# A change to a kernel

A Trainium2 kernel in Tile for eight cores. Each change is traced through the code before it is run; then its result is given, and at the end why.

## The inputs

From the reference program:

~~~python
kernel_name = 'mk_seq_postln_d1_jaxref_r4_dea2df'
~~~

The reference program's inputs, by name, type and shape, before any split over the cores:

~~~text
L0_attn_x: bfloat16 [4, 1024, 256]
L0_attn_norm1_w: bfloat16 [256]
L0_attn_Wx: bfloat16 [256, 256]
L0_attn_Wy: bfloat16 [256, 256]
L0_attn_conv_w: bfloat16 [4, 256]
L0_attn_conv_b: bfloat16 [256]
L0_attn_Wi: bfloat16 [256, 256]
L0_attn_Wa: bfloat16 [256, 256]
L0_attn_lam: bfloat16 [256]
L0_attn_Wo: bfloat16 [256, 256]
L0_attn_norm2_w: bfloat16 [256]
L0_attn_Wg: bfloat16 [256, 1024]
L0_attn_Wu: bfloat16 [256, 1024]
L0_attn_Wd: bfloat16 [1024, 256]
L0_ffn_W1: bfloat16 [256, 1024]
L0_ffn_b1: bfloat16 [1024]
L0_ffn_W2: bfloat16 [1024, 256]
L0_ffn_b2: bfloat16 [256]
~~~

## The kernel

This version passes the check below. Lines that stand in the diff are not repeated here, as marked.

~~~python
import concourse.bass as bass
import concourse.tile as tile
from concourse import mybir
from concourse.masks import make_identity
F32 = mybir.dt.float32
BF = mybir.dt.bfloat16
ALU = mybir.AluOpType
ACT = mybir.ActivationFunctionType
AX = mybir.AxisListType
# ... lines 10 to 15 stand in the diff
class K:
    pass
def kernel(tc, ins, outs):
    nc = tc.nc
    with (
        tc.tile_pool(name="cst", bufs=1) as cst,
# ... lines 22 to 79 stand in the diff
    ones1 = cst.tile([1, 128], BF, name="ones1")
# ... lines 81 to 222 stand in the diff
        V.tensor_copy(out=k.snd[:, 0:2], in_=hl[:, :, 255])
        inc = cc.remote_dma_broadcast_einops(recv[c][:], k.snd[:], remote_sem=cc.sems[c], repeat="R p f -> S p R f")
# ... lines 225 to 395 stand in the diff
~~~

## The check

Each version is built for the chip and then run in the instruction-level simulator with its race detector on. The run must end, and the outputs must be finite and agree with the reference within bounds. A version can fail by a data race, a semaphore race, a deadlock, NaN or inf, wrong values, a read of memory that it has not written, or a refusal by the build. The simulator fills memory that was never written with NaN and refuses most reads of bytes that still belong to an earlier tile. Tile gives a tile its slot at its first write; tiles of one tag take their slots in the order in which the code first writes them, while other ready work may be reordered; a deadlock over slots is found when the kernel is built.

## Change 1, to the kernel above

~~~diff
--- before.py
+++ after.py
@@ -10,6 +10,7 @@
 ENG = mybir.EngineType
 EPS_RMS = 1e-6
 EPS_LN = 1e-5
+NWARM = 9
 GROUPS = [list(range(8))]
 def input_shard_spec():
     return {"L0_attn_x": (("core_a", "core_b"), None, None)}
@@ -22,58 +23,67 @@
         tc.tile_pool(name="sb", bufs=2) as sb,
         tc.tile_pool(name="ps", bufs=1, space=bass.MemoryType.PSUM) as ps,
     ):
-        recv = [cst.tile([128, 8, 4], F32, name=f"recv{c}") for c in range(2)]
+        recv = [cst.tile([128, 8, 6], F32, name=f"recv{c}") for c in range(2)]
         outg = [cst.tile([128, 8, 256], BF, name=f"outg{t}") for t in range(4)]
         with tc.collective(
             replica_groups=GROUPS,
             shared_outs=[r[:] for r in recv] + [o[:] for o in outg],
             sems=6,
         ) as cc:
-            with tc.manual_schedule(engines={ENG.PE, ENG.Activation, ENG.Pool, ENG.SP}):
+            with tc.manual_schedule(engines={ENG.PE, ENG.Activation, ENG.Pool, ENG.SP, ENG.DVE}):
                 body(tc, nc, ins, outs, cst, sb, ps, cc, recv, outg)
 def body(tc, nc, ins, outs, cst, sb, ps, cc, recv, outg):
     V, S, G, T = nc.vector, nc.scalar, nc.gpsimd, nc.tensor
     out = outs[0]
     x = ins["L0_attn_x"]
+    xh = cst.tile([36, 2, 256], BF, name="xh")
+    V.memset(xh[:].bitcast(F32), 0.0)
     xall = cst.tile([128, 8, 256], BF, name="xall")
     xv = x[0].rearrange("(n p) d -> p n d", p=128)
     nc.sync.dma_start(out=xall[:, 0:4, :], in_=xv[:, 0:4, :])
-    vec = cst.tile([24, 128], BF, name="vec")
-    nc.scalar.dma_start(out=vec[4:6, :], in_=ins["L0_attn_lam"].rearrange("(k p) -> k p", p=128))
-    nc.scalar.dma_start(out=vec[0:2, :], in_=ins["L0_attn_norm1_w"].rearrange("(k p) -> k p", p=128))
-    G.dma_start(out=vec[8:16, :], in_=ins["L0_attn_conv_w"].rearrange("t (k p) -> (t k) p", p=128))
-    G.dma_start(out=vec[2:4, :], in_=ins["L0_attn_conv_b"].rearrange("(k p) -> k p", p=128))
-    G.dma_start(out=vec[6:8, :], in_=ins["L0_attn_norm2_w"].rearrange("(k p) -> k p", p=128))
-    G.dma_start(out=vec[16:24, :], in_=ins["L0_ffn_b1"].rearrange("(k p) -> k p", p=128))
-    b2row = cst.tile([1, 256], BF, name="b2row")
+    veca = cst.tile([14, 128], BF, name="veca")
+    vecb = cst.tile([10, 128], BF, name="vecb")
+    def load_vec(eng, t, r0, nm):
+        eng.dma_start(out=t, in_=ins[nm].rearrange("(k p) -> k p", p=128))
+    load_vec(nc.scalar, veca[0:2, :], 0, "L0_attn_norm1_w")
+    load_vec(nc.scalar, veca[4:6, :], 0, "L0_attn_lam")
+    load_vec(nc.scalar, veca[2:4, :], 0, "L0_attn_conv_b")
+    nc.sync.dma_start(out=veca[6:14, :], in_=ins["L0_attn_conv_w"].rearrange("t (k p) -> (t k) p", p=128))
+    G.dma_start(out=xh[32:36, :, :], in_=x[0].rearrange("(s r) d -> r s d", r=256)[252:256, 1:3, :])
+    G.dma_start(out=xh[0:4, 1, :], in_=x[0].rearrange("(s r) d -> s r d", r=256)[0, 252:256, :])
     W = {}
-    def load_w(key, name, eng):
+    def load_w(key, name):
         w = ins[name]
         t = cst.tile([128, w.shape[0] // 128, w.shape[1]], BF, name="w_" + key)
-        eng.dma_start(out=t[:], in_=w.rearrange("(k p) n -> p k n", p=128))
+        nc.sync.dma_start(out=t[:], in_=w.rearrange("(k p) n -> p k n", p=128))
         W[key] = t
-    xh = cst.tile([6, 2, 256], BF, name="xh")
-    load_w("x", "L0_attn_Wx", nc.sync)
-    xs_ = x[0].rearrange("(s r) d -> s r d", r=256)
-    nc.sync.dma_start(out=xh[3:6, :, :], in_=x[0].rearrange("(s r) d -> r s d", r=256)[253:256, 1:3, :])
-    nc.sync.dma_start(out=xh[0:3, 1, :], in_=xs_[0, 253:256, :])
-    load_w("a", "L0_attn_Wa", nc.sync)
-    load_w("i", "L0_attn_Wi", nc.sync)
-    load_w("y", "L0_attn_Wy", nc.sync)
+    load_w("x", "L0_attn_Wx")
     nc.sync.dma_start(out=xall[:, 4:8, :], in_=xv[:, 4:8, :])
-    load_w("o", "L0_attn_Wo", nc.sync)
-    load_w("g", "L0_attn_Wg", nc.sync)
-    load_w("u", "L0_attn_Wu", nc.sync)
-    load_w("d", "L0_attn_Wd", nc.sync)
-    load_w("1", "L0_ffn_W1", nc.sync)
-    load_w("2", "L0_ffn_W2", nc.sync)
+    load_w("y", "L0_attn_Wy")
+    load_w("a", "L0_attn_Wa")
+    load_w("i", "L0_attn_Wi")
+    load_w("o", "L0_attn_Wo")
+    load_w("g", "L0_attn_Wg")
+    load_w("u", "L0_attn_Wu")
+    load_vec(nc.sync, vecb[0:2, :], 0, "L0_attn_norm2_w")
+    load_vec(nc.sync, vecb[2:10, :], 0, "L0_ffn_b1")
+    b2row = cst.tile([1, 256], BF, name="b2row")
     nc.sync.dma_start(out=b2row[:], in_=ins["L0_ffn_b2"].rearrange("(o n) -> o n", o=1))
+    load_w("d", "L0_attn_Wd")
+    load_w("1", "L0_ffn_W1")
+    load_w("2", "L0_ffn_W2")
+    S.preload_act_table(ACT.Sqrt)
     pid = nc.partition_id()
     half = pid % 2
+    pair = pid // 2
     zero = cst.tile([128, 512], BF, name="zero")
-    V.memset(zero[:], 0.0)
+    V.memset(zero[:].bitcast(F32), 0.0)
     nhalf = cst.tile([128, 2], F32, name="nhalf")
     V.memset(nhalf[:], -0.5)
+    epsr = cst.tile([128, 1], F32, name="epsr")
+    V.memset(epsr[:], EPS_RMS)
+    ms1 = [cst.tile([128, 3], F32, name=f"ms1{c}") for c in range(2)]
+    V.memset(ms1[0][:], 1.0)
     hsel = cst.tile([128, 2], F32, name="hsel")
     V.memset(hsel[:, 0:1], 0.0)
     V.memset(hsel[:, 1:2], 1.0)
@@ -81,142 +91,157 @@
     V.memset(ones1[:], 1.0)
     ident = cst.tile([128, 128], BF, name="ident")
     make_identity(nc, ident[:])
-    G.memset(xh[0:3, 0, :], 0.0)
+    ident2 = cst.tile([128, 128], BF, name="ident2")
+    V.tensor_scalar(out=ident2[:], in0=ident[:], scalar1=2.0, scalar2=None, op0=ALU.mult)
     hf = cst.tile([128, 1], F32, name="hf")
     V.tensor_copy(out=hf[:], in_=hsel[:, bass.ds(half, 1)])
-    def mm_tile(nm):
-        return ps.tile([128, 2, 256], F32, name=nm, tag="mm", bufs=4)
+    def mm_tile(nm, shape=(128, 2, 256)):
+        return ps.tile(list(shape), F32, name=nm, tag="mm", bufs=4)
     def tok_tile(nm):
         return ps.tile([128, 2, 256], F32, name=nm, tag="tok", bufs=2)
-    def tp_tile(nm):
-        return ps.tile([128, 2, 256], BF, name=nm, tag="tp", bufs=2)
-    warm = mm_tile("warm")
-    for i in range(9):
+    def tp_tile(nm, w=256):
+        return ps.tile([128, 2, w], BF, name=nm, tag="tp", bufs=2)
+    warm = tok_tile("warm")
+    for i in range(NWARM):
         T.matmul(warm[:].rearrange("p a b -> p (a b)"), lhsT=zero[:, 0:128], rhs=zero[:], start=True, stop=True)
-    vps = ps.tile([128, 24], BF, name="vps", tag="tp", bufs=2)
-    T.transpose(vps[:], vec[:], ident[0:24, 0:24])
-    vf = cst.tile([128, 24], F32, name="vf")
-    V.tensor_copy(out=vf[:], in_=vps[:])
-    n1w, cb, lam, n2w, b1 = vf[:, 0:2], vf[:, 2:4], vf[:, 4:6], vf[:, 6:8], vf[:, 16:24]
-    spl = cst.tile([128, 2], F32, name="spl")
-    S.activation(out=spl[:], in_=lam, func=ACT.Softplus)
-    sp4 = cst.tile([128, 2], F32, name="sp4")
-    V.tensor_scalar(out=sp4[:], in0=spl[:], scalar1=-4.0, scalar2=None, op0=ALU.mult)
-    sp4b = cst.tile([128, 2], F32, name="sp4b")
-    V.tensor_scalar(out=sp4b[:], in0=spl[:], scalar1=-1024.0, scalar2=None, op0=ALU.mult)
-    def rstd_of(ms, eps, shape, nm):
-        ve = sb.tile(shape, F32, name="ve" + nm)
-        r = sb.tile(shape, F32, name="rs" + nm)
-        G.tensor_scalar(out=ve[:], in0=ms, scalar1=eps, scalar2=None, op0=ALU.add)
-        G.tensor_tensor(out=r[:], in0=ve[:], in1=nhalf[0 : shape[0], 0 : shape[1]], op=ALU.pow)
-        return r
     C = [K(), K()]
-    def front_a(c):
-        k = C[c]
-        k.xt = [xall[:, bass.ds(half * 2 + (4 * c + n), 1), :].rearrange("p a b -> p (a b)") for n in range(2)]
-        ms = sb.tile([128, 2], F32, name="ms1")
+    for c in range(2):
+        C[c].xt = [xall[:, bass.ds(half * 2 + (4 * c + n), 1), :].rearrange("p a b -> p (a b)") for n in range(2)]
+    def stats(c):
+        k = C[c]
         junk = sb.tile([128, 2, 256], BF, name="junk")
+        junkh = sb.tile([36, 256], BF, name="junkh")
         V.tensor_tensor_reduce(out=junk[:, 0, :], in0=k.xt[0], in1=k.xt[0], scale=1.0 / 256, scalar=0.0,
-                               op0=ALU.mult, op1=ALU.add, accum_out=ms[:, 0:1])
-        S.activation(out=junk[:, 1, :], in_=k.xt[1], func=ACT.Square, scale=1.0 / 16, accum_out=ms[:, 1:2])
-        r = rstd_of(ms[:], EPS_RMS, [128, 2], "1")
-        xn = sb.tile([128, 2, 256], BF, name="xn")
-        tp = tp_tile("tp1")
-        for n in range(2):
-            V.tensor_scalar(out=xn[:, n, :], in0=k.xt[n], scalar1=r[:, n : n + 1], scalar2=None, op0=ALU.mult)
-        for n in range(2):
+                               op0=ALU.mult, op1=ALU.add, accum_out=ms1[c][:, 0:1])
+        S.activation(out=junk[:, 1, :], in_=k.xt[1], func=ACT.Square, scale=1.0 / 16, accum_out=ms1[c][:, 1:2])
+        if c == 0:
+            k.xhv = xh[:, bass.ds(half, 1), :].rearrange("p a b -> p (a b)")
+            V.tensor_tensor_reduce(out=junkh[:], in0=k.xhv, in1=k.xhv, scale=1.0 / 256, scalar=0.0,
+                                   op0=ALU.mult, op1=ALU.add, accum_out=ms1[c][0:36, 2:3])
+    xnh = cst.tile([36, 256], BF, name="xnh")
+    def rstd1(c):
+        k = C[c]
+        w = 3 - c
+        sd = sb.tile([128, 3], F32, name="sd")
+        S.activation(out=sd[:, 0:w], in_=ms1[c][:, 0:w], func=ACT.Sqrt, bias=epsr[:])
+        k.r1 = sb.tile([128, 3], F32, name="rs1")
+        V.reciprocal(out=k.r1[:, 0:w], in_=sd[:, 0:w])
+        k.xn = sb.tile([128, 2, 256], BF, name="xn")
+        for n in range(2):
+            V.tensor_scalar(out=k.xn[:, n, :], in0=k.xt[n], scalar1=k.r1[:, n : n + 1], scalar2=None, op0=ALU.mult)
+        if c == 0:
+            V.tensor_scalar(out=xnh[:], in0=k.xhv, scalar1=k.r1[0:36, 2:3], scalar2=None, op0=ALU.mult)
+    def tp1(c):
+        k = C[c]
+        k.tp = tp_tile("tp1", 260)
+        b = 32 * c
+        for kk in range(2):
+            fs = slice(kk * 128, kk * 128 + 128)
+            for n in range(2):
+                T.transpose(k.tp[:, kk, 4 + n * 128 : 4 + n * 128 + 128], k.xn[:, n, fs], ident[:])
+            T.transpose(k.tp[:, kk, 0:4], xnh[b : b + 4, fs], ident[b : b + 4, b : b + 4])
+    def vecs_a():
+        vps = ps.tile([128, 14], BF, name="vpsa", tag="tp", bufs=2)
+        T.transpose(vps[:], veca[:], ident[0:14, 0:14])
+        vf = cst.tile([128, 14], F32, name="vfa")
+        V.tensor_copy(out=vf[:], in_=vps[:])
+        return vf
+    def tT(c):
+        k = C[c]
+        k.tT = sb.tile([128, 2, 260], BF, name="tT")
+        V.tensor_scalar(out=k.tT[:, 0, 0:260], in0=k.tp[:, 0, :], scalar1=n1w[:, 0:1], scalar2=None, op0=ALU.mult)
+        if c == 0:
+            S.activation(out=k.tT[:, 1, :], in_=k.tp[:, 1, :], func=ACT.Copy, scale=n1w[:, 1:2])
+        else:
+            V.tensor_scalar(out=k.tT[:, 1, :], in0=k.tp[:, 1, :], scalar1=n1w[:, 1:2], scalar2=None, op0=ALU.mult)
+    def wx(c):
+        k = C[c]
+        k.xps = []
+        for e in range(2):
+            p = mm_tile("xps", (128, 260))
             for kk in range(2):
-                T.transpose(tp[:, kk, n * 128 : n * 128 + 128], xn[:, n, kk * 128 : kk * 128 + 128], ident[:])
-        k.tT = sb.tile([128, 2, 256], BF, name="tT")
-        V.tensor_scalar(out=k.tT[:, 0, :], in0=tp[:, 0, :], scalar1=n1w[:, 0:1], scalar2=None, op0=ALU.mult)
-        S.activation(out=k.tT[:, 1, :], in_=tp[:, 1, :], func=ACT.Copy, scale=n1w[:, 1:2])
-    def halo():
-        xhv = xh[:, bass.ds(half, 1), :].rearrange("p a b -> p (a b)")
-        ms = sb.tile([6, 1], F32, name="msh")
-        junk = sb.tile([6, 256], BF, name="junkh")
-        V.tensor_tensor_reduce(out=junk[:], in0=xhv, in1=xhv, scale=1.0 / 256, scalar=0.0,
-                               op0=ALU.mult, op1=ALU.add, accum_out=ms[:])
-        r = rstd_of(ms[:], EPS_RMS, [6, 1], "h")
-        xn = sb.tile([6, 256], BF, name="xnh")
-        V.tensor_scalar(out=xn[:], in0=xhv, scalar1=r[:], scalar2=None, op0=ALU.mult)
-        tp = ps.tile([128, 2, 8], BF, name="tph", tag="tp", bufs=2)
-        for kk in range(2):
-            T.transpose(tp[:, kk, 0:6], xn[:, kk * 128 : kk * 128 + 128], ident[0:6, 0:6])
-        tTh = sb.tile([128, 2, 6], BF, name="tTh")
-        for kk in range(2):
-            V.tensor_scalar(out=tTh[:, kk, :], in0=tp[:, kk, 0:6], scalar1=n1w[:, kk : kk + 1], scalar2=None, op0=ALU.mult)
-        xp = ps.tile([128, 2, 6], F32, name="xph", tag="tok", bufs=2)
-        for e in range(2):
-            for kk in range(2):
-                T.matmul(xp[:, e, :], lhsT=W["x"][:, kk, e * 128 : e * 128 + 128], rhs=tTh[:, kk, :], start=kk == 0, stop=kk == 1)
-        for c in range(2):
-            C[c].xb = cst.tile([128, 2, 259], BF, name=f"xb{c}")
-            V.tensor_copy(out=C[c].xb[:, :, 0:3], in_=xp[:, :, 3 * c : 3 * c + 3])
+                T.matmul(p[:], lhsT=W["x"][:, kk, e * 128 : e * 128 + 128], rhs=k.tT[:, kk, :], start=kk == 0, stop=kk == 1)
+            k.xps.append(p)
+    def xb(c):
+        k = C[c]
+        k.xb = sb.tile([128, 2, 260], BF, name="xb")
+        if c == 0:
+            S.activation(out=k.xb[:, 0, :], in_=k.xps[0][:], func=ACT.Copy)
+        else:
+            V.tensor_copy(out=k.xb[:, 0, :], in_=k.xps[0][:])
+        V.tensor_copy(out=k.xb[:, 1, :], in_=k.xps[1][:])
+    def conv(c):
+        k = C[c]
+        k.cps = mm_tile("cps")
+        for e in range(2):
+            for t in range(4):
+                T.matmul(k.cps[:, e, :], lhsT=dg[:, t * 2 + e, :], rhs=k.xb[:, e, t + 1 : t + 257], start=t == 0, stop=t == 3)
     def proj(w, rhs, nm):
         p = mm_tile(nm)
         for e in range(2):
             for kk in range(2):
-                T.matmul(p[:, e, :], lhsT=W[w][:, kk, e * 128 : e * 128 + 128], rhs=rhs[:, kk, :], start=kk == 0, stop=kk == 1)
+                T.matmul(p[:, e, :], lhsT=W[w][:, kk, e * 128 : e * 128 + 128], rhs=rhs(kk), start=kk == 0, stop=kk == 1)
         return p
-    def front_x(c):
-        k = C[c]
-        p = proj("x", k.tT, "xps")
-        S.activation(out=k.xb[:, :, 3:259], in_=p[:], func=ACT.Copy)
-    def front_conv(c):
-        k = C[c]
-        p = mm_tile("cps")
-        for e in range(2):
-            for t in range(4):
-                T.matmul(p[:, e, :], lhsT=dg[:, t * 2 + e, :], rhs=k.xb[:, e, t : t + 256], start=t == 0, stop=t == 3)
+    main = slice(4, 260)
+    def y_mm(c):
+        k = C[c]
+        k.yp = proj("y", lambda kk: k.tT[:, kk, main], "yp")
+    def xc_(c):
+        k = C[c]
         k.xc = sb.tile([128, 2, 256], BF, name="xc")
-        V.tensor_scalar(out=k.xc[:, 0, :], in0=p[:, 0, :], scalar1=cb[:, 0:1], scalar2=None, op0=ALU.add)
-        S.activation(out=k.xc[:, 1, :], in_=p[:, 1, :], func=ACT.Identity, bias=cb[:, 1:2])
+        for e in range(2):
+            if c == 0:
+                V.tensor_scalar(out=k.xc[:, e, :], in0=k.cps[:, e, :], scalar1=cb[:, e : e + 1], scalar2=None, op0=ALU.add)
+            else:
+                S.activation(out=k.xc[:, e, :], in_=k.cps[:, e, :], func=ACT.Identity, bias=cb[:, e : e + 1])
     def gates_mm(c):
         k = C[c]
-        k.zr = proj("a", k.xc, "zr")
-        k.zi = proj("i", k.xc, "zi")
-    def y_mm(c):
-        k = C[c]
-        yp = proj("y", k.tT, "yp")
+        k.zr = proj("a", lambda kk: k.xc[:, kk, :], "zr")
+        k.zi = proj("i", lambda kk: k.xc[:, kk, :], "zi")
+    def y_evac0():
+        k = C[0]
         k.y = sb.tile([128, 2, 256], BF, name="y")
-        S.activation(out=k.y[:], in_=yp[:], func=ACT.Copy)
+        V.tensor_copy(out=k.y[:], in_=k.yp[:])
         y2 = sb.tile([128, 2, 256], BF, name="y2")
         G.tensor_tensor(out=y2[:], in0=k.y[:], in1=k.y[:], op=ALU.mult)
         G.tensor_scalar(out=y2[:], in0=y2[:], scalar1=0.044715, scalar2=1.0, op0=ALU.mult, op1=ALU.add)
         k.q = sb.tile([128, 2, 256], BF, name="q")
         G.tensor_tensor(out=k.q[:], in0=y2[:], in1=k.y[:], op=ALU.mult)
-    def gates1(c):
-        k = C[c]
-        tr = sb.tile([128, 2, 256], F32, name="tr")
-        S.activation(out=tr[:], in_=k.zr[:], func=ACT.Tanh, scale=0.5)
-        ti = sb.tile([128, 2, 256], BF, name="ti")
-        S.activation(out=ti[:], in_=k.zi[:], func=ACT.Tanh, scale=0.5)
+    def act_gates(c):
+        k = C[c]
+        k.tr = sb.tile([128, 2, 256], F32, name="tr")
+        k.ti = sb.tile([128, 2, 256], BF, name="ti")
         k.a = sb.tile([128, 2, 256], F32, name="a")
-        for e in range(2):
-            S.activation(out=k.a[:, e, :], in_=tr[:, e, :], func=ACT.Exp, scale=sp4[:, e : e + 1], bias=sp4[:, e : e + 1])
-        sq = sb.tile([128, 2, 256], F32, name="sq")
-        S.activation(out=sq[:], in_=k.a[:], func=ACT.Square)
+        if c == 0:
+            S.activation(out=k.tr[:], in_=k.zr[:], func=ACT.Tanh, scale=0.5)
+        else:
+            sm = sb.tile([128, 2], F32, name="sm")
+            for e in range(2):
+                S.activation(out=k.tr[:, e, :], in_=k.zr[:, e, :], func=ACT.Tanh, scale=0.5, accum_out=sm[:, e : e + 1])
+        for e in range(2):
+            S.activation(out=k.a[:, e, :], in_=k.tr[:, e, :], func=ACT.Exp, scale=sp4[:, e : e + 1], bias=sp4[:, e : e + 1])
+        S.activation(out=k.ti[:], in_=k.zi[:], func=ACT.Tanh, scale=0.5)
+        if c == 1:
+            for e in range(2):
+                S.activation(out=k.snd[:, 4 + e : 5 + e], in_=sm[:, e : e + 1], func=ACT.Exp, scale=sp4[:, e : e + 1], bias=sp4b[:, e : e + 1])
+    def dve_m(c):
+        k = C[c]
         k.m = sb.tile([128, 2, 256], F32, name="m")
-        V.tensor_scalar(out=k.m[:], in0=sq[:], scalar1=1.0, scalar2=-1e-12, op0=ALU.subtract, op1=ALU.min)
+        for e in range(2):
+            V.scalar_tensor_tensor(out=k.m[:, e, :], in0=k.a[:, e, :], scalar=-1.0, in1=k.a[:, e, :], op0=ALU.mult, op1=ALU.mult)
+        V.tensor_scalar(out=k.m[:], in0=k.m[:], scalar1=1.0, scalar2=1e-12, op0=ALU.add, op1=ALU.max)
+    def dve_u(c):
+        k = C[c]
         k.u = sb.tile([128, 2, 256], BF, name="u")
-        V.scalar_tensor_tensor(out=k.u[:], in0=ti[:], scalar=1.0, in1=k.xc[:], op0=ALU.add, op1=ALU.mult)
-        sm = sb.tile([128, 2], F32, name="sm")
-        V.tensor_reduce(out=sm[:], in_=tr[:], axis=AX.X, op=ALU.add)
-        k.snd = cst.tile([128, 4], F32, name=f"snd{c}")
-        for e in range(2):
-            S.activation(out=k.snd[:, 2 + e : 3 + e], in_=sm[:, e : e + 1], func=ACT.Exp, scale=sp4[:, e : e + 1], bias=sp4b[:, e : e + 1])
-    def ygelu(c):
-        k = C[c]
-        th = sb.tile([128, 2, 256], BF, name="th")
-        S.activation(out=th[:], in_=k.q[:], func=ACT.Tanh, scale=0.7978845608028654)
-        k.w = sb.tile([128, 2, 256], BF, name="wy")
-        V.scalar_tensor_tensor(out=k.w[:], in0=th[:], scalar=1.0, in1=k.y[:], op0=ALU.add, op1=ALU.mult)
-    def gates2(c):
-        k = C[c]
-        s = sb.tile([128, 2, 256], BF, name="s")
-        S.activation(out=s[:], in_=k.m[:], func=ACT.Sqrt, scale=-0.25)
+        V.scalar_tensor_tensor(out=k.u[:], in0=k.ti[:], scalar=1.0, in1=k.xc[:], op0=ALU.add, op1=ALU.mult)
+    def act_sqrt(c):
+        k = C[c]
+        k.s = sb.tile([128, 2, 256], BF, name="s")
+        S.activation(out=k.s[:], in_=k.m[:], func=ACT.Sqrt, scale=0.25)
+    def bscan(c):
+        k = C[c]
         k.b = sb.tile([128, 2, 256], BF, name="b")
-        V.tensor_tensor(out=k.b[:], in0=s[:], in1=k.u[:], op=ALU.mult)
+        V.tensor_tensor(out=k.b[:], in0=k.s[:], in1=k.u[:], op=ALU.mult)
         hl = sb.tile([128, 2, 256], F32, name="hl")
         for e in range(2):
             V.tensor_tensor_scan(out=hl[:, e, :], data0=k.a[:, e, :], data1=k.b[:, e, :], initial=0.0, op0=ALU.mult, op1=ALU.add)
@@ -225,171 +250,257 @@
         cc.wait_inc(cc.sems[c], inc, acquire=[recv[c][:]])
     def carry(c):
         k = C[c]
-        pr = sb.tile([128, 2, 4], F32, name="pr")
-        V.tensor_copy(out=pr[:], in_=recv[c][:].rearrange("p (b h) f -> p b h f", h=2)[:, bass.ds(pid // 2, 1), :, :].rearrange("p a h f -> p (a h) f"))
-        LA, PA, LB, PB = pr[:, 0, 0:2], pr[:, 0, 2:4], pr[:, 1, 0:2], pr[:, 1, 2:4]
+        rv = recv[c][:].rearrange("p (b h) f -> p b (h f)", h=2)[:, bass.ds(pair, 1), :].rearrange("p a f -> p (a f)")
         k.carry = sb.tile([128, 2], F32, name="carry")
         if c == 0:
-            V.tensor_scalar(out=k.carry[:], in0=LA, scalar1=hf[:], scalar2=None, op0=ALU.mult)
-            k.cA = cst.tile([128, 2], F32, name="cA")
-            V.tensor_tensor(out=k.cA[:], in0=LA, in1=PB, op=ALU.mult)
-            V.tensor_tensor(out=k.cA[:], in0=k.cA[:], in1=LB, op=ALU.add)
+            V.tensor_scalar(out=k.carry[:], in0=rv[:, 0:2], scalar1=hf[:], scalar2=None, op0=ALU.mult)
         else:
-            cA = C[0].cA
+            pr = sb.tile([128, 12], F32, name="pr")
+            V.tensor_copy(out=pr[:], in_=rv)
+            LA, PA, HB = pr[:, 0:2], pr[:, 4:6], pr[:, 8:10]
             d = sb.tile([128, 2], F32, name="dcar")
-            V.tensor_tensor(out=d[:], in0=PA, in1=cA[:], op=ALU.mult)
+            V.tensor_tensor(out=d[:], in0=PA, in1=HB, op=ALU.mult)
             V.tensor_tensor(out=d[:], in0=d[:], in1=LA, op=ALU.add)
-            V.tensor_tensor(out=d[:], in0=d[:], in1=cA[:], op=ALU.subtract)
-            V.scalar_tensor_tensor(out=k.carry[:], in0=d[:], scalar=hf[:], in1=cA[:], op0=ALU.mult, op1=ALU.add)
-    def rescan(c):
-        k = C[c]
-        hs = sb.tile([128, 2, 256], F32, name="hs")
-        k.hy = sb.tile([128, 2, 256], BF, name="hy")
-        for n in range(2):
-            sl = slice(n * 128, n * 128 + 128)
-            for e in range(2):
-                init = k.carry[:, e : e + 1] if n == 0 else hs[:, e, 127:128]
-                V.tensor_tensor_scan(out=hs[:, e, sl], data0=k.a[:, e, sl], data1=k.b[:, e, sl], initial=init, op0=ALU.mult, op1=ALU.add)
-            V.scalar_tensor_tensor(out=k.hy[:, :, sl], in0=hs[:, :, sl], scalar=0.5, in1=k.w[:, :, sl], op0=ALU.mult, op1=ALU.mult)
-    def wo(c):
-        k = C[c]
-        p = tok_tile("wop")
-        ms = sb.tile([128, 2], F32, name="ms2")
-        k.r0 = sb.tile([128, 2, 256], F32, name="r0")
-        un = sb.tile([128, 2, 256], BF, name="un")
-        for n in range(2):
-            T.matmul(p[:, n, :], lhsT=ident[:], rhs=k.xt[n], start=True, stop=False)
-            for kk in range(2):
-                T.matmul(p[:, n, :], lhsT=k.hy[:, kk, n * 128 : n * 128 + 128], rhs=W["o"][:, kk, :], start=False, stop=kk == 1)
-        for n in range(2):
-            junk = sb.tile([128, 256], BF, name="junk2")
-            S.activation(out=junk[:], in_=p[:, n, :], func=ACT.Square, scale=1.0 / 16, accum_out=ms[:, n : n + 1])
-        r = rstd_of(ms[:], EPS_RMS, [128, 2], "2")
-        for n in range(2):
-            V.tensor_scalar(out=un[:, n, :], in0=p[:, n, :], scalar1=r[:, n : n + 1], scalar2=None, op0=ALU.mult)
-        for n in range(2):
-            V.tensor_tensor(out=k.r0[:, n, :], in0=p[:, n, :], in1=k.xt[n], op=ALU.add)
-        tp = tp_tile("tp2")
-        for n in range(2):
-            for kk in range(2):
-                T.transpose(tp[:, kk, n * 128 : n * 128 + 128], un[:, n, kk * 128 : kk * 128 + 128], ident[:])
+            V.tensor_tensor(out=d[:], in0=d[:], in1=HB, op=ALU.subtract)
+            V.scalar_tensor_tensor(out=k.carry[:], in0=d[:], scalar=hf[:], in1=HB, op0=ALU.mult, op1=ALU.add)
+    def th0():
+        k = C[0]
+        k.th = sb.tile([128, 2, 256], BF, name="th")
+        S.activation(out=k.th[:], in_=k.q[:], func=ACT.Tanh, scale=0.7978845608028654)
+    def w0():
+        k = C[0]
+        k.w = sb.tile([128, 2, 256], BF, name="wy")
+        V.scalar_tensor_tensor(out=k.w[:], in0=k.th[:], scalar=1.0, in1=k.y[:], op0=ALU.add, op1=ALU.mult)
+    def yg1():
+        k = C[1]
+        k.w = sb.tile([128, 2, 256], BF, name="wy")
+        S.activation(out=k.w[:], in_=k.yp[:], func=ACT.Gelu_apprx_tanh)
+    def rescan(c, n):
+        k = C[c]
+        if n == 0:
+            k.hs = sb.tile([128, 2, 256], F32, name="hs")
+            k.hy = sb.tile([128, 2, 256], BF, name="hy")
+        sl = slice(n * 128, n * 128 + 128)
+        for e in range(2):
+            init = k.carry[:, e : e + 1] if n == 0 else k.hs[:, e, 127:128]
+            V.tensor_tensor_scan(out=k.hs[:, e, sl], data0=k.a[:, e, sl], data1=k.b[:, e, sl], initial=init, op0=ALU.mult, op1=ALU.add)
+        if c == 0:
+            V.scalar_tensor_tensor(out=k.hy[:, :, sl], in0=k.hs[:, :, sl], scalar=0.5, in1=k.w[:, :, sl], op0=ALU.mult, op1=ALU.mult)
+        else:
+            V.tensor_tensor(out=k.hy[:, :, sl], in0=k.hs[:, :, sl], in1=k.w[:, :, sl], op=ALU.mult)
+    def hfin0():
+        V.tensor_copy(out=C[1].snd[:, 2:4], in_=C[0].hs[:, :, 255])
+    def rstd_of(ms, eps, w, nm):
+        ve = sb.tile([128, w], F32, name="ve" + nm)
+        r = sb.tile([128, w], F32, name="rs" + nm)
+        G.tensor_scalar(out=ve[:], in0=ms, scalar1=eps, scalar2=None, op0=ALU.add)
+        G.tensor_tensor(out=r[:], in0=ve[:], in1=nhalf[:, 0:w], op=ALU.pow)
+        return r
+    def wo(c, n):
+        k = C[c]
+        if n == 0:
+            k.h1 = tok_tile("h1")
+            k.ms2 = sb.tile([128, 2], F32, name="ms2")
+        p = k.h1
+        T.matmul(p[:, n, :], lhsT=ident[:], rhs=k.xt[n], start=True, stop=False)
+        for kk in range(2):
+            T.matmul(p[:, n, :], lhsT=k.hy[:, kk, n * 128 : n * 128 + 128], rhs=W["o"][:, kk, :], start=False, stop=kk == 1)
+        junk = sb.tile([128, 256], BF, name="junk2")
+        S.activation(out=junk[:], in_=p[:, n, :], func=ACT.Square, scale=1.0 / 16, accum_out=k.ms2[:, n : n + 1])
+    def un(c):
+        k = C[c]
+        r = rstd_of(k.ms2[:], EPS_RMS, 2, "2")
+        k.un = sb.tile([128, 2, 256], BF, name="un")
+        V.tensor_scalar(out=k.un[:, 0, :], in0=k.h1[:, 0, :], scalar1=r[:, 0:1], scalar2=None, op0=ALU.mult)
+        S.activation(out=k.un[:, 1, :], in_=k.h1[:, 1, :], func=ACT.Copy, scale=r[:, 1:2])
+    def uT(c):
+        k = C[c]
+        tp = tp_tile("tp2", 256)
+        for kk in range(2):
+            for n in range(2):
+                T.transpose(tp[:, kk, n * 128 : n * 128 + 128], k.un[:, n, kk * 128 : kk * 128 + 128], ident[:])
         k.uT = sb.tile([128, 2, 256], BF, name="uT")
         V.tensor_scalar(out=k.uT[:, 0, :], in0=tp[:, 0, :], scalar1=n2w[:, 0:1], scalar2=None, op0=ALU.mult)
         S.activation(out=k.uT[:, 1, :], in_=tp[:, 1, :], func=ACT.Copy, scale=n2w[:, 1:2])
-    def gu(c):
-        k = C[c]
-        k.act = sb.tile([128, 8, 256], BF, name="act")
-        for jj in range(4):
-            g = mm_tile("gp")
+    def gu(c, jj):
+        k = C[c]
+        if jj == 0:
+            k.act = sb.tile([128, 8, 256], BF, name="act")
+        g = mm_tile("gp")
+        u = mm_tile("up")
+        for wt, p in (("g", g), ("u", u)):
             for j in range(2):
                 J = (jj * 2 + j) * 128
                 for kk in range(2):
-                    T.matmul(g[:, j, :], lhsT=W["g"][:, kk, J : J + 128], rhs=k.uT[:, kk, :], start=kk == 0, stop=kk == 1)
-            u = mm_tile("up")
-            for j in range(2):
-                J = (jj * 2 + j) * 128
-                for kk in range(2):
-                    T.matmul(u[:, j, :], lhsT=W["u"][:, kk, J : J + 128], rhs=k.uT[:, kk, :], start=kk == 0, stop=kk == 1)
-            gg = sb.tile([128, 2, 256], BF, name="gg", bufs=3)
-            S.activation(out=gg[:], in_=g[:], func=ACT.Gelu_apprx_tanh)
-            V.tensor_tensor(out=k.act[:, jj * 2 : jj * 2 + 2, :], in0=u[:], in1=gg[:], op=ALU.mult)
+                    T.matmul(p[:, j, :], lhsT=W[wt][:, kk, J : J + 128], rhs=k.uT[:, kk, :], start=kk == 0, stop=kk == 1)
+        gg = sb.tile([128, 2, 256], BF, name="gg", bufs=3)
+        S.activation(out=gg[:], in_=g[:], func=ACT.Gelu_apprx_tanh)
+        V.tensor_tensor(out=k.act[:, jj * 2 : jj * 2 + 2, :], in0=u[:], in1=gg[:], op=ALU.mult)
+    def down(c):
+        k = C[c]
+        k.r1p = tok_tile("r1p")
+        for n in range(2):
+            T.matmul(k.r1p[:, n, :], lhsT=ident2[:], rhs=k.xt[n], start=True, stop=False)
+            for kk in range(2):
+                T.matmul(k.r1p[:, n, :], lhsT=k.hy[:, kk, n * 128 : n * 128 + 128], rhs=W["o"][:, kk, :], start=False, stop=False)
+            for j in range(8):
+                T.matmul(k.r1p[:, n, :], lhsT=k.act[:, j, n * 128 : n * 128 + 128], rhs=W["d"][:, j, :], start=False, stop=j == 7)
     def ln_stats(src, n, mv):
         st = sb.tile([128, 6], F32, name="st")
         V.bn_stats(out=st[:], in_=src)
         V.bn_aggr(out=mv[:, n, :], in_=st[:])
-    def down(c):
-        k = C[c]
-        p = tok_tile("dp")
-        r1 = sb.tile([128, 2, 256], F32, name="r1")
+    def ln1(c):
+        k = C[c]
         mv = sb.tile([128, 2, 2], F32, name="mv")
         k.x1 = sb.tile([128, 2, 256], BF, name="x1")
         for n in range(2):
-            for j in range(8):
-                T.matmul(p[:, n, :], lhsT=k.act[:, j, n * 128 : n * 128 + 128], rhs=W["d"][:, j, :], start=j == 0, stop=j == 7)
-        for n in range(2):
-            V.tensor_tensor(out=r1[:, n, :], in0=p[:, n, :], in1=k.r0[:, n, :], op=ALU.add)
-            ln_stats(r1[:, n, :], n, mv)
-        r = rstd_of(mv[:, :, 1], EPS_LN, [128, 2], "3")
-        for n in range(2):
-            V.tensor_scalar(out=k.x1[:, n, :], in0=r1[:, n, :], scalar1=mv[:, n, 0:1], scalar2=r[:, n : n + 1], op0=ALU.subtract, op1=ALU.mult)
+            ln_stats(k.r1p[:, n, :], n, mv)
+        r = rstd_of(mv[:, :, 1], EPS_LN, 2, "3")
+        for n in range(2):
+            V.tensor_scalar(out=k.x1[:, n, :], in0=k.r1p[:, n, :], scalar1=mv[:, n, 0:1], scalar2=r[:, n : n + 1], op0=ALU.subtract, op1=ALU.mult)
     def x1T(c):
         k = C[c]
-        tp = tp_tile("tp3")
-        for n in range(2):
-            for kk in range(2):
+        tp = tp_tile("tp3", 256)
+        for kk in range(2):
+            for n in range(2):
                 T.transpose(tp[:, kk, n * 128 : n * 128 + 128], k.x1[:, n, kk * 128 : kk * 128 + 128], ident[:])
         k.x1T = sb.tile([128, 2, 256], BF, name="x1T")
-        V.tensor_copy(out=k.x1T[:], in_=tp[:])
-    def w1(c):
-        k = C[c]
-        k.h = sb.tile([128, 8, 256], BF, name="h")
-        for jj in range(4):
-            p = mm_tile("hp")
-            for j in range(2):
-                J = (jj * 2 + j) * 128
-                for kk in range(2):
-                    T.matmul(p[:, j, :], lhsT=W["1"][:, kk, J : J + 128], rhs=k.x1T[:, kk, :], start=kk == 0, stop=kk == 1)
-            a, b = jj * 2, jj * 2 + 1
-            S.activation(out=k.h[:, a, :], in_=p[:, 0, :], func=ACT.Relu, bias=b1[:, a : a + 1])
-            V.tensor_scalar(out=k.h[:, b, :], in0=p[:, 1, :], scalar1=b1[:, b : b + 1], scalar2=0.0, op0=ALU.add, op1=ALU.max)
+        V.tensor_copy(out=k.x1T[:, 0, :], in_=tp[:, 0, :])
+        S.activation(out=k.x1T[:, 1, :], in_=tp[:, 1, :], func=ACT.Copy)
+    def w1(c, jj):
+        k = C[c]
+        if jj == 0:
+            k.h = sb.tile([128, 8, 256], BF, name="h")
+        p = mm_tile("hp")
+        for j in range(2):
+            J = (jj * 2 + j) * 128
+            for kk in range(2):
+                T.matmul(p[:, j, :], lhsT=W["1"][:, kk, J : J + 128], rhs=k.x1T[:, kk, :], start=kk == 0, stop=kk == 1)
+        a, b = jj * 2, jj * 2 + 1
+        S.activation(out=k.h[:, a, :], in_=p[:, 0, :], func=ACT.Relu, bias=b1[:, a : a + 1])
+        V.tensor_scalar(out=k.h[:, b, :], in0=p[:, 1, :], scalar1=b1[:, b : b + 1], scalar2=0.0, op0=ALU.add, op1=ALU.max)
     def w2(c):
         k = C[c]
         p = tok_tile("op")
-        mv = sb.tile([128, 2, 2], F32, name="mv2")
+        k.op = p
         for n in range(2):
             T.matmul(p[:, n, :], lhsT=ident[:], rhs=k.x1[:, n, :], start=True, stop=False)
             T.matmul(p[:, n, :], lhsT=ones1[:], rhs=b2row[:], start=False, stop=False)
             for j in range(8):
                 T.matmul(p[:, n, :], lhsT=k.h[:, j, n * 128 : n * 128 + 128], rhs=W["2"][:, j, :], start=False, stop=j == 7)
+    def ln2(c):
+        k = C[c]
+        mv = sb.tile([128, 2, 2], F32, name="mv2")
+        rr = []
+        for n in range(2):
+            ln_stats(k.op[:, n, :], n, mv)
         for n in range(2):
             t = 2 * c + n
-            ln_stats(p[:, n, :], n, mv)
-            r = rstd_of(mv[:, n, 1:2], EPS_LN, [128, 1], "4")
-            o = sb.tile([128, 256], BF, name="o")
-            V.tensor_scalar(out=o[:], in0=p[:, n, :], scalar1=mv[:, n, 0:1], scalar2=r[:], op0=ALU.subtract, op1=ALU.mult)
+            r = rstd_of(mv[:, n, 1:2], EPS_LN, 1, "4")
+            o = sb.tile([128, 256], BF, name="o", bufs=4)
+            V.tensor_scalar(out=o[:], in0=k.op[:, n, :], scalar1=mv[:, n, 0:1], scalar2=r[:], op0=ALU.subtract, op1=ALU.mult)
             inc = cc.remote_dma_broadcast_einops(outg[t][:], o[:], remote_sem=cc.sems[2 + t], repeat="R p f -> S p R f")
             cc.wait_inc(cc.sems[2 + t], inc, acquire=[outg[t][:]])
             ov = out.rearrange("b (c h n p) d -> c n p b h d", c=2, h=2, n=2)[c, n]
             og = outg[t][:].rearrange("p (b h) d -> p b h d", h=2)
             for h in range(2):
                 nc.sync.dma_start(out=ov[:, :, h, :], in_=og[:, :, h, :])
-    front_a(0)
-    halo()
-    front_x(0)
+    for c in range(2):
+        C[c].snd = cst.tile([128, 6], F32, name=f"snd{c}")
+        V.memset(C[c].snd[:], 0.0)
+    stats(0)
+    vfa = vecs_a()
+    n1w, cb, lam = vfa[:, 0:2], vfa[:, 2:4], vfa[:, 4:6]
+    rstd1(0)
     dg = cst.tile([128, 8, 128], BF, name="dg")
     G.tensor_tensor(
         out=dg[:],
         in0=ident[:].unsqueeze(1).broadcast_to([128, 8, 128]),
-        in1=vf[:, 8:16].unsqueeze(2).broadcast_to([128, 8, 128]),
+        in1=vfa[:, 6:14].unsqueeze(2).broadcast_to([128, 8, 128]),
         op=ALU.mult,
     )
-    front_conv(0)
+    tp1(0)
+    tT(0)
+    stats(1)
+    wx(0)
+    xb(0)
+    y_mm(0)
+    rstd1(1)
+    spl = cst.tile([128, 2], F32, name="spl")
+    S.activation(out=spl[:], in_=lam, func=ACT.Softplus)
+    S.preload_act_table(ACT.Exp)
+    conv(0)
+    xc_(0)
+    tp1(1)
+    y_evac0()
+    sp4 = cst.tile([128, 2], F32, name="sp4")
+    V.tensor_scalar(out=sp4[:], in0=spl[:], scalar1=-4.0, scalar2=None, op0=ALU.mult)
+    sp4b = cst.tile([128, 2], F32, name="sp4b")
+    V.tensor_scalar(out=sp4b[:], in0=spl[:], scalar1=-1024.0, scalar2=None, op0=ALU.mult)
     gates_mm(0)
-    front_a(1)
-    gates1(0)
-    front_x(1)
-    front_conv(1)
-    y_mm(0)
+    tT(1)
+    act_gates(0)
+    wx(1)
+    dve_m(0)
+    xb(1)
+    dve_u(0)
+    act_sqrt(0)
+    bscan(0)
+    conv(1)
+    xc_(1)
     gates_mm(1)
-    ygelu(0)
-    gates2(0)
     y_mm(1)
-    gates1(1)
-    ygelu(1)
+    th0()
+    act_gates(1)
+    w0()
     carry(0)
-    rescan(0)
-    wo(0)
-    gates2(1)
-    gu(0)
+    rescan(0, 0)
+    rescan(0, 1)
+    hfin0()
+    wo(0, 0)
+    wo(0, 1)
+    dve_m(1)
+    dve_u(1)
+    vpsb = ps.tile([128, 10], BF, name="vpsb", tag="tp", bufs=2)
+    T.transpose(vpsb[:], vecb[:], ident[0:10, 0:10])
+    vfb = cst.tile([128, 10], F32, name="vfb")
+    V.tensor_copy(out=vfb[:], in_=vpsb[:])
+    n2w, b1 = vfb[:, 0:2], vfb[:, 2:10]
+    act_sqrt(1)
+    un(0)
+    uT(0)
+    bscan(1)
+    yg1()
+    gu(0, 0)
+    gu(0, 1)
     carry(1)
-    rescan(1)
+    rescan(1, 0)
+    gu(0, 2)
+    rescan(1, 1)
+    gu(0, 3)
+    wo(1, 0)
+    wo(1, 1)
     down(0)
-    wo(1)
-    gu(1)
+    un(1)
+    uT(1)
+    ln1(0)
+    gu(1, 0)
+    gu(1, 1)
+    gu(1, 2)
     x1T(0)
-    w1(0)
+    gu(1, 3)
+    w1(0, 0)
+    w1(0, 1)
+    w1(0, 2)
+    w1(0, 3)
     down(1)
+    ln1(1)
     w2(0)
+    ln2(0)
     x1T(1)
-    w1(1)
+    w1(1, 0)
+    w1(1, 1)
+    w1(1, 2)
+    w1(1, 3)
     w2(1)
+    ln2(1)
~~~

### Trace

1. Hunks in order.
- `NWARM = 9` is a new constant.
- `recv` goes from 4 to 6 columns, and DVE joins the manually ordered engines.
- `vec` splits into `veca` [14,128] and `vecb` [10,128]. `xh` becomes [36,2,256] with its halos at partitions 0 and 32. Loads are reordered and `preload_act_table` is added.
- New constants: `epsr`, `ms1`, `ident2`.
- PSUM tags stay `mm` x4, `tok` x2, `tp` x2. `warm` moves to `tok`.
- The front end is split into stages. The halo is folded into 260-wide `tp1`, `tT`, `xps` and `xb`.
- `snd` becomes [128,6]. `carry` uses a true state H, written by `hfin0`.
- `r0`/`r1` in SBUF give way to `r1p` accumulated in PSUM. The call order is new.

2. Halo data. `V.memset(xh[:].bitcast(F32), 0.0)` covers 36 rows x 2 x 128 words, the whole tile. Rows 32:36 then get s=1,2, and rows 0:4 of column 1 get s=0. A core's segment is s = half + 2c, from `half * 2 + (4 * c + n)` in 128-token blocks.
- c=0, half 0 needs zeros and finds the memset. c=0, half 1 needs s=0 and finds it.
- c=1 needs s=1+half and finds `xh[32:36, half]`.

Both DMAs follow the memset in the code, and Tile orders that write after write. The rows are written.

3. Does `rstd1(0)` read unwritten statistics? Width is 3 - 0 = 3. `V.memset(ms1[0][:], 1.0)` fills all 128 rows, then columns 0 and 1 and rows 0:36 of column 2 are overwritten. For c=1 the width is 2, and columns 0 and 1 are both written by `stats(1)`. A zero halo row gives sqrt(1e-6) = 1e-3 and reciprocal 1000, and 0 x 1000 = 0. No NaN arises.

4. Halo transposes. `T.transpose(k.tp[:, kk, 0:4], xnh[b : b + 4, fs], ident[b : b + 4, b : b + 4])` uses b = 0 or 32. Both operands start at the same legal row group, and the output is 128 x 4. The Trainium skill's PSUM page says that 2-byte transposes write paired slots. Starts are at bytes 0 and 520 (halo) and 8, 264, 528, 784 (body), all multiples of 4, with even counts. `vpsa` (14) and `vpsb` (10) are even too. Each pair fills its own aligned word.
Could a write from row tile 32 meet a full-array write in the same bank? The tensor page lets matmuls overlap on distinct row groups. The full transpose occupies all four groups, so it shares group 1 with the small one. No two small transposes on different row groups go into one `tp1` tile. This closes.

5. Convolution indices. Token i sits in column 4+i, and `k.xb[:, e, t + 1 : t + 257]` reads column i+t+1, which is token i+t-3. Before, token i sat at 3+i and the read was i+t, the same token. The last read is t=3, columns 4 to 259, inside 260. `xps` is 260 fp32 = 1040 bytes, inside a bank.

6. Vector rows. `veca`: norm1 0:2, conv_b 2:4, lam 4:6, conv_w 6:14. The reads are `vfa[:, 0:2]`, `2:4`, `4:6` and `6:14`. `vecb`: norm2 0:2, b1 2:10, read as `vfb[:, 0:2]` and `2:10`. All 14 and 10 rows are loaded. The names are assigned before the calls that use them: `sp4` and `sp4b` before `act_gates(0)`, `n2w` before `uT(0)`, `b1` before `w1`.

7. Slots of `mm`, four. First writes: xps0a, xps0b, yp0, cps0, zr0, zi0, xps1a, xps1b, cps1, zr1, zi1, yp1, then gp/up.
- zr0 and zi0 need xps0a/b, read in `xb(0)`, earlier.
- xps1a/b need yp0 and cps0, read in `y_evac0` and `xc_(0)`, earlier.
- cps1 and zr1 need zr0 and zi0, read in `act_gates(0)`, earlier.
- zi1 and yp1 need xps1a/b, read in `xb(1)`, earlier.
- The first gp/up pair needs cps1 and zr1. The second needs zi1 and yp1. yp1 is read by `yg1()`, printed just before `gu(0, 0)`.

Later pairs free themselves through Gelu and the product. No release points forward.

8. Slots of `tok`: warm, h1_0, h1_1, r1p0, r1p1, op0, op1. r1p0 needs h1_0, last read in `un(0)`. r1p1 needs h1_1, read in `un(1)`. op0 needs r1p0, read in `ln1(0)`. op1 needs r1p1, read in `ln1(1)`. All come before. `tp`: vpsa, tp1_0, tp1_1, vpsb, tp2_0, tp2_1, tp3_0, tp3_1. Each third tile follows the evacuation of the first. In `sb`, tags used more than twice (`junk2`, `st`, `ve4`, `rs4`, `gg`) have their last accesses printed before the reuse, and `o` has four slots for four tiles. With DVE in program order, every dependency goes backward.

9. Exchange. `snd` is zeroed on both chunks before use, so the broadcast of `snd[0]` reads written columns 2:6. For chunk 1, columns 4:6 come from the two Exp calls, 2:4 from `hfin0()` and 0:2 from the scan end. All are printed before or inside `bscan(1)`. `hfin0` depends on `recv[0]`, and each core sends chunk 0 in `bscan(0)` before needing it. No cycle between cores follows. Each `recv[c]` has its own semaphore and one broadcast.

10. Carry arithmetic. After `"p (b h) f -> p b (h f)"` the pair's row has 12 values: LA 0:2, PA 4:6, HB 6+2 = 8:10. Chunk 0: carry = LA x hf. Chunk 1: half 0 gets HB, and half 1 gets PA x HB + LA. PA is exp(sp4 x sum(tr) + 256 x sp4), and 256 x -4 = -1024 matches `sp4b`. The sum now comes from Tanh's `accum_out`, fp32, per e. Correct.

11. Gates. `dve_m` gives max(1 - a², 1e-12), and `scale=0.25` gives half the root, matching the old negated form. Chunk 0 keeps 0.5 x (1+tanh) x y. Chunk 1 takes `Gelu_apprx_tanh` with no 0.5 factor, and `rescan` multiplies without 0.5 there. Consistent.

12. Residual. The old r1 was down + (x + wo) + x = down + 2x + wo. The new one sums `ident2` x xt, hy x Wo and act x Wd in one group per n: start on the first, stop at j=7. The two groups in a bank run one after the other, so the second start's clearing of bits, which the PSUM page says leaves data, harms nothing. `hy` is still live, with two tiles in two slots.

13. Legality. GpSimd operands (`y2`, `q`, `dg`, `ve`, `r`) are all SBUF; `yp` is evacuated by `V.tensor_copy`. VectorE takes at most one PSUM tensor input in the new forms: `act` has u in PSUM and gg in SBUF. ScalarE and VectorE reads of one bank in `tT`, `un` and `uT` are tracked by Tile per bank. `preload_act_table` and `bitcast` are builder calls whose bodies are not printed; nothing printed contradicts their use.

14. Weighing. No fault was found. The riskiest new access is chunk 1's carry reading `HB`, closed by `hfin0()` standing before `bscan(1)`. Next is `yp1` held across many stages, closed by `yg1()` before `gu(0, 0)`. The forecast is a pass, with residual doubt on the unseen builder calls.

Verdict before the run: it passes the check (chance of passing: 82 in 100).

### Result

The version passed the check.

## Why change 1 passed

A near version produced NaN or inf:

~~~text
concourse.bass_interp.WorkerFailure: Worker process crashed during simulation: 1 (exit code 1), 2 (exit code 1), 3 (exit code 1), 4 (exit code 1), 5 (exit code 1), 7 (exit code 1), 8 (exit code 1)
Worker 1 raised bass_rust.NonfiniteError: vpsa_200 has 256 nan elements, 12.5%
(The other workers' errors are in this exception's `raised`, and on stderr.)
~~~

From that version to this one (the hunks that bear on the fault; 3 others are left out):

~~~diff
--- before.py
+++ after.py
@@ -42,5 +42,5 @@
     xv = x[0].rearrange("(n p) d -> p n d", p=128)
     nc.sync.dma_start(out=xall[:, 0:4, :], in_=xv[:, 0:4, :])
-    veca = cst.tile([16, 128], BF, name="veca")
+    veca = cst.tile([14, 128], BF, name="veca")
     vecb = cst.tile([10, 128], BF, name="vecb")
     def load_vec(eng, t, r0, nm):
@@ -49,5 +49,5 @@
     load_vec(nc.scalar, veca[4:6, :], 0, "L0_attn_lam")
     load_vec(nc.scalar, veca[2:4, :], 0, "L0_attn_conv_b")
-    nc.sync.dma_start(out=veca[8:16, :], in_=ins["L0_attn_conv_w"].rearrange("t (k p) -> (t k) p", p=128))
+    nc.sync.dma_start(out=veca[6:14, :], in_=ins["L0_attn_conv_w"].rearrange("t (k p) -> (t k) p", p=128))
     G.dma_start(out=xh[32:36, :, :], in_=x[0].rearrange("(s r) d -> r s d", r=256)[252:256, 1:3, :])
     G.dma_start(out=xh[0:4, 1, :], in_=x[0].rearrange("(s r) d -> s r d", r=256)[0, 252:256, :])
@@ -140,7 +142,7 @@
             T.transpose(k.tp[:, kk, 0:4], xnh[b : b + 4, fs], ident[b : b + 4, b : b + 4])
     def vecs_a():
-        vps = ps.tile([128, 16], BF, name="vpsa", tag="tp", bufs=2)
-        T.transpose(vps[:], veca[:], ident[0:16, 0:16])
-        vf = cst.tile([128, 16], F32, name="vfa")
+        vps = ps.tile([128, 14], BF, name="vpsa", tag="tp", bufs=2)
+        T.transpose(vps[:], veca[:], ident[0:14, 0:14])
+        vf = cst.tile([128, 14], F32, name="vfa")
         V.tensor_copy(out=vf[:], in_=vps[:])
         return vf
@@ -412,5 +417,5 @@
         out=dg[:],
         in0=ident[:].unsqueeze(1).broadcast_to([128, 8, 128]),
-        in1=vfa[:, 8:16].unsqueeze(2).broadcast_to([128, 8, 128]),
+        in1=vfa[:, 6:14].unsqueeze(2).broadcast_to([128, 8, 128]),
         op=ALU.mult,
     )
~~~

The place most easily broken is the packed vector tile. The builder fills `veca` with four DMAs: rows 0:2, 4:6 and 2:4 through `load_vec`, and `veca[6:14, :]` for the convolution weights. Together they cover exactly the 14 rows declared, and `T.transpose(vps[:], veca[:], ident[0:14, 0:14])` reads all of them. The reads `vfa[:, 6:14]` for `dg` and `vfa[:, 0:6]` in three pairs match that packing.

The near version declared `veca` with 16 rows and loaded the convolution weights at 8:16, so rows 6:8 were written by nothing. The whole-tile transpose turned those two rows into two columns of `vpsa`: 2 x 128 = 256 elements of 16 x 128 = 2048, which is 12.5%, exactly the message's count. The rule is the check's own: never-written memory holds NaN, and the whole-tile read met it.

After the transpose only the whole-tile copy `V.tensor_copy(out=vf[:], in_=vps[:])` takes those two columns, since the reads of `vfa` stop at 6 and resume at 8. The message names `vpsa`, the transpose's output, and not a final value. The remaining risk of the change, the chunk 1 carry, holds because `hfin0()` fills `snd[:, 2:4]` before `bscan(1)` broadcasts it.

On a chip. No chip run of this version is shown, and a pass in the simulator leaves that open.

The trace in hindsight. The forecast was right. Step 6 decided it: the loads 0:2, 2:4, 4:6 and 6:14 sum to 14, and "All 14 and 10 rows are loaded" is the very property whose loss produced the near version's 256 NaN elements. Step 14 ranked the chunk 1 carry and `yp1` as the riskiest accesses and did not list the vector tile, though step 6 had already closed it. Step 13 rested on builder calls not printed, `preload_act_table` and `bitcast`; the pass settles that the build accepts them here. The pass also settles the slot orders of steps 7 and 8.

To carry over. When separately loaded vectors are repacked into one tile that is then transposed whole and copied out whole, add up the loaded rows against the declared rows, because a gap whose columns no line after the copy uses is still carried over by the transpose and read by the copy.
